# A change to a kernel

A Trainium2 kernel in raw Bass. Each change is traced through the code before it is run; then its result is given, and at the end why.

## The inputs

From the reference program:

~~~python
kernel_name = 'mk_decoder_preln_d2_seqx_r8_85d0f6'
~~~

The reference program's inputs, by name, type and shape:

~~~text
x: float32 [4, 256, 256]
ctx_512: float32 [4, 256, 64]
mask_SxS2_bk1: bool [256, 256]
mask_BxS2_bf0: bool [4, 256]
L0_attn_Wq: float32 [3, 256, 256]
L0_attn_Wk: float32 [3, 256, 256]
L0_attn_Wv: float32 [3, 256, 256]
L0_attn_fc_w: float32 [256, 256]
L0_attn_fc_b: float32 [256]
L0_xattn_W_k: float32 [64, 64]
L0_xattn_b_k: float32 [64]
L0_xattn_ln_gamma: float32 [256]
L0_xattn_ln_beta: float32 [256]
L0_ffn_W_up: float32 [16, 448, 256]
L0_ffn_W_gate: float32 [16, 448, 256]
L0_ffn_W_down: float32 [16, 256, 448]
L0_ffn_gate_inp: float32 [16, 256]
L1_attn_Wq: float32 [256, 256]
L1_attn_Wk: float32 [256, 256]
L1_attn_Wv: float32 [256, 256]
L1_attn_Wb: float32 [256, 16]
L1_attn_bb: float32 [16]
L1_attn_Wo: float32 [256, 256]
L1_xattn_Wq: float32 [64, 64]
L1_xattn_bq: float32 [64]
L1_xattn_Wk: float32 [64, 64]
L1_xattn_bk: float32 [64]
L1_ffn_gate_w: float32 [256, 64]
L1_ffn_gate_proj: float32 [64, 256, 96]
L1_ffn_up_proj: float32 [64, 256, 96]
L1_ffn_down_proj: float32 [64, 96, 256]
~~~

## The kernel

This version passes the check below. Parts that the changes do not touch are left out, as marked.

~~~python
from contextlib import ExitStack
import numpy as np
import concourse.bass as bass
from concourse import mybir
F32 = mybir.dt.float32
F32R = mybir.dt.float32r
BF16 = mybir.dt.bfloat16
F16 = mybir.dt.float16
I32 = mybir.dt.int32
U8 = mybir.dt.uint8
ALU = mybir.AluOpType
ACT = mybir.ActivationFunctionType
AX = mybir.AxisListType
P = 128
B, S, C = 4, 256, 256
# ... lines 16 to 51 left out
def rsqrt(dve, link, out, v, t):
    link(dve.tensor_scalar(t.bitcast(I32), v.bitcast(I32), 1, None, ALU.logical_shift_right))
    link(dve.tensor_scalar(out.bitcast(I32), t.bitcast(I32), -1.0, float(0x5F3759DF), ALU.mult, ALU.add))
    for _ in range(3):
        link(dve.tensor_tensor(t, out, out, ALU.mult))
        link(dve.tensor_tensor(t, t, v, ALU.mult))
        link(dve.tensor_scalar(t, t, -0.5, 1.5, ALU.mult, ALU.add))
# ... lines 59 to 61 left out
        last = pe.matmul(out, stationary[a], moving[b], start=start and n == 0, stop=stop and n == 2,
                         skip_group_check=True)
    return last
def prologue(nc, k, io, norm):
    ctx = k.ctx
    sb = lambda name, shape, dt: ctx.enter_context(nc.sbuf_tensor(name, shape, dt))
    sem = lambda name: stage_semaphore(nc, k, name)
# ... lines 69 to 184 left out
class LayerNorm:
    def __init__(self, nc, k, name):
        sem = lambda what: stage_semaphore(nc, k, f"{name}_{what}")
# ... lines 188 to 190 left out
    def normalise(self, dve):
# ... lines 192 to 200 left out
        link(dve.tensor_scalar(k.ln_v[:], mv[:, :, 1], LN_EPS, None, ALU.add))
# ... lines 202 to 249 left out
def attention0(nc, k, io):
    sem = lambda what: stage_semaphore(nc, k, f"a0_{what}")
    with ExitStack() as own:
# ... lines 253 to 269 left out
        with nc.Block() as block:
# ... lines 271 to 274 left out
            def _(pool):
                pool.wait_ge(bias_in, 16)
                for t in range(TILES):
                    last = pool.tensor_tensor(k.x[:, t, :], k.x[:, t, :], fcb[:], ALU.add)
                last.then_inc(biased, 1)
            @block.tensor
            def _(pe):
# ... lines 282 to 290 left out
                def attend(n):
                    b, h = its[n]
                    pe.wait_ge(e_low, n + 1)
                    pe.wait_ge(v_done, n + 1)
                    if h == 0 and b >= 2:
                        pe.wait_ge(added, b - 1)
                    for q in range(TPB):
                        for m in range(TPB):
                            last = split_matmul(pe, k.ps[:, b % 2, q * C:(q + 1) * C],
                                                [t[:, n % 2, m, q * P:(q + 1) * P] for t in e],
                                                [t[:, n % 2, m, :] for t in v],
                                                start=h == 0 and q == 0 and m == 0,
                                                stop=h == AH - 1 and m == TPB - 1)
                    last.then_inc(summed, 1)
                pe.wait_ge(y_low, len(y_jobs))
                for n, (b, h) in enumerate(its):
# ... lines 307 to 326 left out
                    if n >= 1:
                        attend(n - 1)
                attend(len(its) - 1)
# ... lines 330 to 349 left out
            def _(dve):
# ... lines 351 to 356 left out
                def add(b):
                    dve.wait_ge(summed, AH * (b + 1))
                    if b == 0:
                        dve.wait_ge(biased, 1)
                    xb = k.x[:, b * TPB:(b + 1) * TPB, :]
                    dve.tensor_tensor(xb, k.ps[:, b % 2, :].rearrange("p (t c) -> p t c", t=TPB), xb, ALU.add)\
                       .then_inc(added, 1)
# ... lines 364 to 370 left out
                for n, (b, h) in enumerate(its):
# ... lines 372 to 388 left out
                    if h == 0 and b >= 1:
                        add(b - 1)
                add(B - 1)
def cross0(nc, k, io, weights):
    sem = lambda what: stage_semaphore(nc, k, f"x0_{what}")
    with ExitStack() as own:
# ... lines 395 to 407 left out
        with nc.Block() as block:
# ... lines 409 to 442 left out
            def _(dve):
                link = make_link(dve, step)
                for b in range(B):
                    tok = slice(b * S, (b + 1) * S)
                    dve.tensor_tensor(p32[:, :, tok], k.xt[0][:, :, tok].bitcast(F32), k.xt[1][:, :, tok].bitcast(F32),
                                      ALU.add).then_inc(whole, 1)
# ... lines 449 to 457 left out
                link(dve.tensor_scalar(k.ln_v[:], k.ln_mv[:, :, 1], 1e-6, None, ALU.add))
# ... lines 459 to 466 left out
                link(dve.tensor_tensor(sim[:], sim[:], whole_row(beta), ALU.add))
                dve.tensor_reduce(nmax[:], sim[:], AX.X, ALU.max, negate=True).then_inc(ready, 1)
                for t in range(TILES):
                    dve.wait_ge(exped, t + 1)
                    link(dve.reciprocal(rden[:, t:t + 1], den[:, t:t + 1]))
                    dve.scalar_tensor_tensor(out=k.x[:, t, :], in0=sim[:, t, :], scalar=rden[:, t:t + 1],
                                             in1=k.x[:, t, :], op0=ALU.mult, op1=ALU.add).then_inc(added, 1)
                dve.wait_ge(added, TILES)
def top_weights(dve, link, k, logits, r, chosen, width, top, wait_exp, signal_exp):
    for t in range(TILES):
        last = dve.max(r.top8[:, t, :], logits[:, t, 0:width])
# ... lines 478 to 484 left out
        last = dve.match_replace(chosen[:, t, :], r.top8[:, t, :], logits[:, t, :], -r.least)
# ... lines 486 to 489 left out
    link(dve.tensor_reduce(r.sum[:], r.w[:], AX.X, ALU.add))
# ... lines 491 to 497 left out
class Experts0Weights:
    def __init__(self, nc, k, io, own):
        sem = lambda what: stage_semaphore(nc, k, f"e0_{what}")
# ... lines 501 to 528 left out
def experts0(nc, k, io, weights):
    sem = lambda what: stage_semaphore(nc, k, f"e0_{what}")
    with ExitStack() as own:
# ... lines 532 to 548 left out
        with nc.Block() as block:
# ... lines 550 to 620 left out
            def _(dve):
# ... lines 622 to 632 left out
                with dve.Fori(0, PAIRS) as pair:
# ... lines 634 to 641 left out
                    for t in range(TILES):
                        dve.wait_ge(down_product, 8 * pair + t + 17)
                        for e in range(2):
                            last = dve.scalar_tensor_tensor(
                                out=k.x[:, t, :], in0=k.ps[:, 4 + 2 * (t % 2) + e, 0:C],
                                scalar=r.w[:, t, bass.ds(2 * pair + e, 1)], in1=k.x[:, t, :], op0=ALU.mult, op1=ALU.add)
# ... lines 648 to 651 left out
HN, HD = 16, 16
# ... lines 653 to 659 left out
def attention1(nc, k, io):
    sem = lambda what: stage_semaphore(nc, k, f"a1_{what}")
    with ExitStack() as own:
# ... lines 663 to 678 left out
        e_turned, et_out, s_ready, s_turn, s_out = (sem("e_turned"), sem("et_out"), sem("s_ready"), sem("s_turn"),
                                                    sem("s_out"))
# ... lines 681 to 683 left out
        r_product, r_ready, u_product, u_out = sem("r_product"), sem("r_ready"), sem("u_product"), sem("u_out")
        o_product, o_ready, o_turned, ot_out, wo_product, added = (sem("o_product"), sem("o_ready"), sem("o_turned"),
# ... lines 686 to 691 left out
        with ExitStack() as first:
# ... lines 693 to 704 left out
                    sp.dma_start(w32[:, :, at:at + n], m.rearrange("(k p) n -> p k n", p=P)).then_inc(w_in, 16)
                    at += n
                sp.dma_start(tables[:], io["rope"].rearrange("(t p) a d -> p t a d", p=P)).then_inc(w_in, 16)
                sp.dma_start(bb[:], io["a1_bb"].rearrange("(a n) -> a n", a=1).broadcast_to([P, HN])).then_inc(w_in, 16)
                sp.dma_start(wo[:], io["a1_wo"].rearrange("(k p) n -> p k n", p=P)).then_inc(w_in, 16)
            def prepare(pool):
                pool.memset(identb[:], 0.0).then_inc(const_set, 1)
                pool.memset(mask[KK][:], 0.0).then_inc(const_set, 1)
                pool.memset(mask[QK][:], 0.0).then_inc(const_set, 1)
                pool.memset(not_first[:], 1.0).then_inc(const_set, 1)
                pool.memset(inv[:], 0.0).then_inc(const_set, 1)
                pool.wait_ge(const_set, 5)
                pool.affine_select(out=identb[:], in_=identb[:], compare_op=ALU.not_equal, fill=1.0, base=0,
                                   pattern=[[-1, P]], channel_multiplier=1).then_inc(const_set, 1)
                for kind, op in ((KK, ALU.is_gt), (QK, ALU.is_ge)):
                    pool.affine_select(out=mask[kind][:], in_=mask[kind][:], compare_op=op, fill=MASKED, base=0,
                                       pattern=[[-1, P]], channel_multiplier=1).then_inc(const_set, 1)
                pool.affine_select(out=not_first[:], in_=not_first[:], compare_op=ALU.is_gt, fill=0.0, base=0,
                                   pattern=[[P, TPB]], channel_multiplier=1).then_inc(const_set, 1)
                pool.affine_select(out=inv[:], in_=inv[:], compare_op=ALU.not_equal, fill=1.0, base=0,
                                   pattern=[[1, BLOCK], [-1, BLOCK]], channel_multiplier=0).then_inc(const_set, 1)
                pool.wait_ge(w_in, 16 * 7)
                pool.tensor_tensor(w[0][:], w32[:], k.one[:].rearrange("p (a c) -> p a c", a=1)
                                   .broadcast_to([P, KC, NW + VB]), ALU.mult).then_inc(w_split, 1)
                pool.wait_ge(w_split, 1)
                pool.tensor_tensor(w[1][:], w32[:], w[0][:].bitcast(F32), ALU.subtract).then_inc(w_split, 1)
            layernorm(nc, k, "ln3", fetch, prepare)
            with nc.Block() as block:
                @block.gpsimd
                def _(pool):
                    for t in range(TILES):
                        pool.wait_ge(rope_b, t + 1)
                        pool.tensor_tensor(qk[:, t, :, :, :].rearrange("p a h d -> p (a h) d"), ra[:, t % 2, :, :],
                                           rb[:, t % 2, :, :], ALU.add).then_inc(rotated, 1)
                @block.tensor
                def _(pe):
                    pe.wait_ge(w_split, 2)
                    for t in range(TILES):
                        if t >= 2:
                            pe.wait_ge(rope_b, t - 1)
                            pe.wait_ge(v_out, t - 1)
                        for at, n, bank in ((0, NW, 0), (NW, VB, 1)):
                            for c in range(KC):
                                last = split_matmul(pe, k.ps[:, 2 * (t % 2) + bank, 0:n],
                                                    [x[:, c, t * P:(t + 1) * P] for x in k.xt],
                                                    [x[:, c, at:at + n] for x in w], start=c == 0, stop=c == KC - 1)
                        last.then_inc(projected, 1)
                @block.scalar
                def _(act):
                    for t in range(TILES):
                        act.wait_ge(projected, t + 1)
                        act.activation(v[:, t, :, :].rearrange("p h d -> p (h d)"),
                                       k.ps[:, 2 * (t % 2) + 1, 0:HN * HD], ACT.Copy)
                        act.activation(beta[:, t, :], k.ps[:, 2 * (t % 2) + 1, HN * HD:VB], ACT.Copy).then_inc(v_out, 1)
                @block.vector
                def _(dve):
                    for t in range(TILES):
                        x = k.ps[:, 2 * (t % 2), :].rearrange("p (h d) -> p h d", d=HD)
                        table = lambda n, a, z: tables[:, t % TPB, n:n + 1, a:z].broadcast_to([P, 2 * HN, z - a])
                        dve.wait_ge(projected, t + 1)
                        if t >= 2:
                            dve.wait_ge(rotated, t - 1)
                        dve.tensor_tensor(ra[:, t % 2, :, :], x, table(0, 0, HD), ALU.mult)
                        dve.tensor_tensor(rb[:, t % 2, :, 0:8], x[:, :, 8:16], table(1, 0, 8), ALU.mult)
                        dve.tensor_tensor(rb[:, t % 2, :, 8:16], x[:, :, 0:8], table(1, 8, 16), ALU.mult)\
                           .then_inc(rope_b, 1)
                    dve.wait_ge(v_out, TILES)
                    dve.tensor_tensor(beta[:], beta[:], bb[:].rearrange("p (a h) -> p a h", a=1).broadcast_to([P, TILES, HN]),
                                      ALU.add)
        slots = tmp("slots", [P, 3, HN, SLOT], F32)
        lt = [tmp(f"lt{m}", [P, GROUPS, S], F32R) for m in range(3)]
        nmax = tmp("nmax", [P, 2, B, HN, TPB], F32)
        den = tmp("den", [P, 2, B, HN, TPB], F32)
        rden = tmp("rden", [P, HN, TPB], F32)
        srow = tmp("srow", [P, B, HN, TPB], F32)
        s_turned = tmp("s_turned", [HN * TPB, P], F32)
        s_blk = tmp("s_blk", [P, BLOCK], F32)
        e = tmp("e", [P, 2, 2, E1COLS], F32)
        dg = tmp("dg", [P, HN, TPB, BLOCK], F32)
        blk = tmp("blk", [P, BLOCK, BLOCK], F32)
# ... lines 785 to 792 stand in the diff
        pair_of = lambda b, n: (PAIRS1 * b + n, n // (HN // 2), 2 * (n % (HN // 2)))
        OWN = {12: range(1, 8), 13: range(8, 11), 14: range(11, 14), 15: range(14, 17)}
# ... lines 795 to 800 stand in the diff
                pool.memset(slots[:, :, :, 3 * HD:SLOT], 0.0).then_inc(pads, 1)
                def slots_low(b, t):
                    pool.wait_ge(slot_high, TPB * b + t + 1)
                    for which, type_, at in ((0, LQ, 2), (1, LK, 2), (1, RK, 1)):
                        last = pool.tensor_tensor(
                            slots[:, type_, :, at * HD:(at + 1) * HD], qk[:, TPB * b + t, which, :, :],
                            slots[:, LQ if which == 0 else LK, :, 0:HD], ALU.subtract)
                    last.then_inc(slot_done, 1)
                def diagonal(b, n):
                    at, kind, head = pair_of(b, n)
                    pool.wait_ge(exped, at + 1)
                    if n == 0 and b >= 1:
                        pool.wait_ge(de_out, 16 * 8 * b)
                    for q in range(P // BLOCK):
                        for t in range(TPB):
                            col = (2 * P if t else 0) + BLOCK * q
                            rows = slice(BLOCK * q, BLOCK * (q + 1))
                            pool.tensor_copy(dg[rows, head:head + 2, t, :], e[rows, at % 2, :, col:col + BLOCK])\
                                .then_inc(diag_out, 1)
                for b in range(B):
                    if b == 0:
                        slots_low(0, 0)
                    slots_low(b, 1)
                    for n in range(HN // 2):
                        diagonal(b, n)
                    if b + 1 < B:
                        slots_low(b + 1, 0)
            @block.sync
            def _(sp):
                for b in range(B):
                    sp.wait_ge(diag_out, 8 * (HN // 2) * (b + 1))
                    for t in range(TPB):
                        for q in range(P // BLOCK):
                            sp.dma_start(de[b, :, t, q, :, :].rearrange("h r c -> r h c"),
                                         dg[BLOCK * q:BLOCK * (q + 1), :, t, :]).then_inc(de_out, 16)
                    sp.wait_ge(de_out, 16 * 8 * (b + 1))
                    if b >= 1:
                        sp.wait_ge(inverted, b)
                    sp.dma_start(blk[:].rearrange("p r c -> p (r c)"),
                                 de[b].rearrange("h t q r c -> (h t q) (r c)")).then_inc(blk_in, 16)
                    sp.wait_ge(s_out, b + 1)
                    sp.dma_start(ds[b], s_turned[:]).then_inc(ds_out, 16)
                    sp.wait_ge(ds_out, 16 * (b + 1))
                    sp.dma_start(s_blk[:], ds[b].rearrange("a (q r) -> (a q) r", q=P // BLOCK)).then_inc(s_in, 16)
                    sp.wait_ge(inverted, b + 1)
                    sp.dma_start(dy[b].rearrange("h t q c r -> (h t q) (c r)"),
                                 inv[:].rearrange("p c r -> p (c r)")).then_inc(dy_out, 16)
                    sp.wait_ge(dy_out, 16 * (b + 1))
                    if b >= 2:
                        sp.wait_ge(u_product, 8 * (b - 1))
                    for t in range(TPB):
                        for q in range(P // BLOCK):
                            sp.dma_start(xt[b % 2][BLOCK * q:BLOCK * (q + 1), t, :, :],
                                         dy[b, :, t, q, :, :].rearrange("h c r -> c h r")).then_inc(xt_in[b % 2], 16)
            @block.tensor
            def _(pe):
                def turn_slots(b, f):
                    t, type_, part = f // 6, f // 2 % 3, f % 2
                    if f < 2:
                        if b >= 1:
                            pe.wait_ge(et_out, 2 * PAIRS1 * b)
                    else:
                        pe.wait_ge(a_out[f % 2], 6 * b + f // 2)
                    pe.wait_ge(slot_done, TPB * b + t + 1)
                    for g in range(4):
                        last = pe.transpose(k.ps[:, 4 + f % 2, g * P:(g + 1) * P],
                                            slots[:, type_, :, :].rearrange("p h s -> p (h s)")
                                            [:, (4 * part + g) * P:(4 * part + g + 1) * P], k.ident[:])
                    last.then_inc(a_turned, 1)
                def scores(b, n):
                    at, kind, head = pair_of(b, n)
                    if at >= 2:
                        pe.wait_ge(exped, at - 1)
                    if n == 0:
                        for parity in range(2):
                            pe.wait_ge(a_out[parity], 6 * (b + 1))
                    left = lt[LK if kind == KK else LQ]
                    for i in range(2):
                        g, rows = (head + i) // 2, slice(SLOT * i, SLOT * i + 3 * HD)
                        bank = k.ps[:, 2 * (at % 2) + i, :]
                        pe.matmul(bank[:, 0:P], left[rows, g, 0:P], lt[RK][rows, g, 0:P], start=True, stop=False,
                                  skip_group_check=True)
                        pe.matmul(bank[:, P:E1COLS], left[rows, g, P:S], lt[RK][rows, g, 0:S], start=False, stop=False,
                                  skip_group_check=True)
                    for i in range(2):
                        bank = k.ps[:, 2 * (at % 2) + i, :]
                        for col in (0, 2 * P):
                            last = pe.matmul(bank[:, col:col + P], identb[:], mask[kind][:], start=False, stop=True,
                                             skip_group_check=True)
                    last.then_inc(scored, 1)
                def turn_e(b, n):
                    at, kind, head = pair_of(b, n)
                    pe.wait_ge(exped, at + 1)
                    for i in range(2):
                        m = 2 * at + i
                        if n == 0:
                            pe.wait_ge(a_out[i], 6 * (b + 1))
                        else:
                            pe.wait_ge(et_out, m - 1)
                        for g in range(3):
                            last = pe.transpose(k.ps[:, 4 + i, g * P:(g + 1) * P],
                                                e[:, at % 2, i, g * P:(g + 1) * P], k.ident[:])
                        last.then_inc(e_turned, 1)
                def turn_s(b):
                    pe.wait_ge(s_ready, b + 1)
                    if b >= 2:
                        pe.wait_ge(added, b - 1)
                    pe.transpose(k.ps[0:HN * TPB, 7, 0:P], srow[:, b, :, :].rearrange("p h t -> p (h t)"), k.ident[:])\
                      .then_inc(s_turn, 1)
                def solve_rest(b, s):
                    t, q = s // 4, s % 4
                    rows = slice(BLOCK * q, BLOCK * (q + 1))
                    if s == 0:
                        return
                    pe.wait_ge(u_out, 8 * b + s)
                    for h in range(HN):
                        terms = []
                        if t == 1:
                            terms.append((et[KK][b % 2][:, h, P + BLOCK * q:P + BLOCK * (q + 1)], u[:, 0, h, :]))
                        if q > 0:
                            col = (2 * P if t else 0) + BLOCK * q
                            terms.append((et[KK][b % 2][0:BLOCK * q, h, col:col + BLOCK], u[0:BLOCK * q, t, h, :]))
                        for n, (left, right) in enumerate(terms):
                            last = pe.matmul(k.ps[rows, 6, h * HD:(h + 1) * HD], left, right, start=n == 0,
                                             stop=n == len(terms) - 1, skip_group_check=True)
                    last.then_inc(r_product, 1)
                def solve_block(b, s):
                    t, q = s // 4, s % 4
                    rows = slice(BLOCK * q, BLOCK * (q + 1))
                    if s == 0:
                        pe.wait_ge(xt_in[b % 2], 16 * 8 * (b // 2 + 1))
                        pe.wait_ge(et_out, 2 * PAIRS1 * b + HN)
                        if b >= 1:
                            pe.wait_ge(u_out, 8 * b)
                            pe.wait_ge(o_product, b)
                    else:
                        pe.wait_ge(r_ready, 7 * b + s)
                    for h in range(HN):
                        right = v[rows, TPB * b, h, :] if s == 0 else rhs[rows, h, :]
# ... lines 940 to 951 stand in the diff
                        out = k.ps[:, 7, 256 + h * HD:256 + (h + 1) * HD]
# ... lines 953 to 959 stand in the diff
                        for t in range(TPB):
                            last = pe.transpose(k.ps[:, 7, (c * TPB + t) * P:(c * TPB + t + 1) * P],
                                                o[:, t, :, :].rearrange("p h d -> p (h d)")[:, c * P:(c + 1) * P], k.ident[:])
                    last.then_inc(o_turned, 1)
                def project(b):
                    pe.wait_ge(ot_out, b + 1)
                    for t in range(TPB):
                        for c in range(KC):
                            last = pe.matmul(k.ps[:, 7, t * C:(t + 1) * C], ot[:, c, t * P:(t + 1) * P], wo[:, c, :],
                                             start=c == 0, stop=c == KC - 1, skip_group_check=True)
                    last.then_inc(wo_product, 1)
# ... lines 971 to 987 stand in the diff
                            solve_rest(back, row)
                        if front < B and n >= 1:
# ... lines 990 to 995 stand in the diff
                        turn_e(front, PAIRS1 - 1)
            @block.scalar
            def _(act):
                def slots_high(b, t):
                    if b + t > 0:
                        act.wait_ge(a_turned, 12 * b + 6 * t)
                    for which, type_, stride in ((0, LQ, 1), (1, LK, 1), (1, RK, 2)):
                        out = slots[:, type_, :, 0:3 * HD].rearrange("p h (a d) -> p h a d", a=3)[:, :, 0:stride + 1:stride, :]
                        last = act.activation(out.bitcast(F32R), qk[:, TPB * b + t, which, :, :]
                                              .rearrange("p h (a d) -> p h a d", a=1).broadcast_to([P, HN, 2, HD]),
                                              ACT.Copy)
                    last.then_inc(slot_high, 1)
                def exps(b, n):
                    at, kind, head = pair_of(b, n)
                    act.wait_ge(maxed, 2 * (at + 1))
                    if at >= 2:
                        act.wait_ge(e_turned, 2 * (at - 1))
                        if (at - 2) % PAIRS1 < HN // 2:
                            last_b, last_n = (at - 2) // PAIRS1, (at - 2) % PAIRS1
                            act.wait_ge(diag_out, 8 * (HN // 2 * last_b + last_n + 1))
                    for i in range(2):
                        bank = k.ps[:, 2 * (at % 2) + i, :]
                        for t, cols in ((0, slice(0, P)), (1, slice(P, E1COLS))):
                            last = act.activation(e[:, at % 2, i, cols], bank[:, cols], ACT.Exp,
                                                  bias=nmax[:, kind, b, head + i, t:t + 1],
                                                  accum_out=den[:, kind, b, head + i, t:t + 1])
                    last.then_inc(exped, 1)
                def out_e(b, n):
                    at, kind, head = pair_of(b, n)
                    if b >= 2 and n % 8 == 0:
                        act.wait_ge(o_product, b - 1)
                    for i in range(2):
                        act.wait_ge(e_turned, 2 * at + i + 1)
                        act.activation(et[kind][b % 2][:, head + i, :], k.ps[:, 4 + i, 0:E1COLS], ACT.Copy)\
                           .then_inc(et_out, 1)
                def out_slots(b, f):
                    t, type_, part = f // 6, f // 2 % 3, f % 2
                    if b >= 1 and f == 1:
                        act.wait_ge(scored, PAIRS1 * b)
                    act.wait_ge(a_turned, 12 * b + f + 1)
                    act.activation(lt[type_][:, 4 * part:4 * part + 4, t * P:(t + 1) * P],
                                   k.ps[:, 4 + f % 2, :].rearrange("p (g c) -> p g c", g=4), ACT.Copy)\
                       .then_inc(a_out[1], 1)
                act.wait_ge(pads, 1)
                slots_high(0, 0)
                for it in range(B + 2):
                    front, done = it, it - 2
# ... lines 1043 to 1056 stand in the diff
                        if n == 10:
                            act.wait_ge(s_turn, front + 1)
# ... lines 1059 to 1065 stand in the diff
            def _(dve):
                link = make_link(dve, step)
                def out_slots(b, f):
                    t, type_, part = f // 6, f // 2 % 3, f % 2
                    if b >= 1 and f == 0:
                        dve.wait_ge(scored, PAIRS1 * b)
                    dve.wait_ge(a_turned, 12 * b + f + 1)
                    dve.tensor_copy(lt[type_][:, 4 * part:4 * part + 4, t * P:(t + 1) * P],
                                    k.ps[:, 4 + f % 2, :].rearrange("p (g c) -> p g c", g=4)).then_inc(a_out[0], 1)
                def maxima(b, n):
                    at, kind, head = pair_of(b, n)
                    dve.wait_ge(scored, at + 1)
                    pair = k.ps[:, 2 * (at % 2):2 * (at % 2) + 2, :]
                    for t, cols in ((0, slice(0, P)), (1, slice(P, E1COLS))):
                        dve.tensor_reduce(nmax[:, kind, b, head:head + 2, t], pair[:, :, cols], AX.X, ALU.max, negate=True)\
                           .then_inc(maxed, 1)
                def factors(b):
                    dve.wait_ge(exped, PAIRS1 * b + HN // 2)
                    link(dve.reciprocal(rden[:], den[:, KK, b, :, :]))
                    s = srow[:, b, :, :]
                    link(dve.tensor_tensor(s, rden[:], beta[:, TPB * b:TPB * (b + 1), :].rearrange("p t h -> p h t"),
                                           ALU.mult))
                    dve.tensor_tensor(s, s, not_first[:].rearrange("p (a t) -> p a t", a=1).broadcast_to([P, HN, TPB]),
                                      ALU.mult).then_inc(s_ready, 1)
                def invert(b, rows):
                    if rows[0] == 1:
                        dve.wait_ge(blk_in, 16 * (b + 1))
                        dve.wait_ge(s_in, 16 * (b + 1))
                        if b >= 1:
                            dve.wait_ge(dy_out, 16 * b)
                    for r in rows:
                        terms = prod[:, 0:r * r].rearrange("p (c j) -> p c j", c=r)
                        link(dve.scalar_tensor_tensor(out=terms, in0=inv[:, 0:r, 0:r], scalar=s_blk[:, r:r + 1],
                                                      in1=blk[:, r:r + 1, 0:r].broadcast_to([P, r, r]),
                                                      op0=ALU.mult, op1=ALU.mult))
                        last = dve.tensor_reduce(inv[:, 0:r, r], terms, AX.X, ALU.add, negate=True)
                        if r == BLOCK - 1:
                            last.then_inc(inverted, 1)
                        else:
                            link(last)
                def right_side(b, s):
                    t, q = s // 4, s % 4
                    rows = slice(BLOCK * q, BLOCK * (q + 1))
# ... lines 1109 to 1114 stand in the diff
                    dve.tensor_tensor(rhs[rows, :, :], v[rows, TPB * b + t, :, :], rhs[rows, :, :], ALU.subtract)\
                       .then_inc(r_ready, 1)
                def out_u(b, s):
                    t, q = s // 4, s % 4
                    rows = slice(BLOCK * q, BLOCK * (q + 1))
                    dve.wait_ge(u_product, 8 * b + s + 1)
                    dve.tensor_copy(u[rows, t, :, :].rearrange("p h d -> p (h d)"), k.ps[rows, 6, 256:512])\
                       .then_inc(u_out, 1)
                def weigh_o(b):
                    link(dve.reciprocal(rden[:], den[:, QK, b, :, :]))
                    dve.wait_ge(o_product, b + 1)
                    if b >= 1:
                        dve.wait_ge(o_turned, b)
                    for t in range(TPB):
                        last = dve.tensor_tensor(o[:, t, :, :], k.ps[:, 7, t * 256:(t + 1) * 256].rearrange("p (h d) -> p h d", h=HN),
                                                 rden[:, :, t:t + 1].broadcast_to([P, HN, HD]), ALU.mult)
                    last.then_inc(o_ready, 1)
                def add(b):
                    dve.wait_ge(wo_product, b + 1)
                    xb = k.x[:, TPB * b:TPB * (b + 1), :]
                    dve.tensor_tensor(xb, k.ps[:, 7, :].rearrange("p (t c) -> p t c", t=TPB), xb, ALU.add).then_inc(added, 1)
                for it in range(B + 2):
                    front, back, done = it, it - 1, it - 2
# ... lines 1138 to 1149 stand in the diff
                        if front < B:
# ... lines 1151 to 1156 stand in the diff
                            invert(front, OWN[n])
                        if 0 <= back < B and n in BEFORE:
                            invert(back, BEFORE[n])
def cross1(nc, k, io, weights):
    sem = lambda what: stage_semaphore(nc, k, f"x1_{what}")
    with ExitStack() as own:
        tmp = lambda name, shape, dt: own.enter_context(nc.sbuf_tensor(f"x1_{name}", shape, dt))
        scores = tmp("scores", [P, TILES, S], F32)
        query_mask = tmp("query_mask", [P, TPB, S], U8)
        key_mask = tmp("key_mask", [P, B, S], U8)
        masked = tmp("masked", [P, TILES, S], F32)
        nmax = tmp("nmax", [P, TILES], F32)
        den = tmp("den", [P, TILES], F32)
        loaded, step, ready, exped = sem("loaded"), sem("step"), sem("ready"), sem("exped")
        with nc.Block() as block:
            @block.sync
            def _(sp):
                sp.dma_start(scores[:], k.scores_x).then_inc(loaded, 16)
                sp.dma_start(query_mask[:], io["x1_mask"].rearrange("(t p) s -> p t s", p=P)).then_inc(loaded, 16)
                sp.dma_start(key_mask[:], io["x1_pad"].rearrange("(a b) s -> a b s", a=1).broadcast_to([P, B, S]))\
                  .then_inc(loaded, 16)
                weights.fetch_first(sp)
            @block.gpsimd
            def _(pool):
                weights.prepare(pool)
            @block.scalar
            def _(act):
                for t in range(TILES):
                    act.wait_ge(ready, t // TPB + 1)
                    act.activation(scores[:, t, :], scores[:, t, :], ACT.Exp, bias=nmax[:, t:t + 1]).then_inc(exped, 1)
            @block.vector
            def _(dve):
                link = make_link(dve, step)
                dve.wait_ge(loaded, 48)
                for b in range(B):
                    last = dve.tensor_tensor(masked[:, TPB * b:TPB * (b + 1), :], query_mask[:],
                                             key_mask[:, b:b + 1, :].broadcast_to([P, TPB, S]), ALU.max)
                link(last)
                for b in range(B):
                    tiles = slice(TPB * b, TPB * (b + 1))
                    link(dve.tensor_tensor(scores[:, tiles, :], scores[:, tiles, :], k.xn[:, tiles, :], ALU.mult))
                    link(dve.scalar_tensor_tensor(out=scores[:, tiles, :], in0=masked[:, tiles, :], scalar=MASKED,
                                                  in1=scores[:, tiles, :], op0=ALU.mult, op1=ALU.add))
                    dve.tensor_reduce(nmax[:, tiles], scores[:, tiles, :], AX.X, ALU.max, negate=True).then_inc(ready, 1)
                for t in range(TILES):
                    dve.wait_ge(exped, t + 1)
                    link(dve.scalar_tensor_tensor(out=scores[:, t, :], in0=masked[:, t, :], scalar=0.5, in1=scores[:, t, :],
                                                  op0=ALU.is_lt, op1=ALU.mult, accum_out=den[:, t:t + 1]))
                    link(dve.reciprocal(den[:, t:t + 1], den[:, t:t + 1]))
                    last = dve.scalar_tensor_tensor(out=k.x[:, t, :], in0=scores[:, t, :], scalar=den[:, t:t + 1],
                                                    in1=k.x[:, t, :], op0=ALU.mult, op1=ALU.add)
                link(last)
E1, H1, TOP1 = 64, 96, 8
CHUNKS = E1 * H1 // P
WCOLS = 2 * C + C
RING = 4
class Experts1Weights:
    def __init__(self, nc, k, io, own):
        sem = lambda what: stage_semaphore(nc, k, f"e1_{what}")
        tmp = lambda name, shape, dt: own.enter_context(nc.sbuf_tensor(f"e1_{name}", shape, dt))
        self.k, self.router, self.source = k, io["e1_router"], io["e1_w"]
        self.gate_w = tmp("gate_w", [P, KC, E1], F32)
        self.gate_s = [tmp(f"gate_s{s}", [P, KC, E1], F32R) for s in range(2)]
        self.spread = tmp("spread", [P, CHUNKS * P], F16)
        self.staged = tmp("staged", [P, RING, WCOLS], F32)
        self.w = tmp("wb", [P, RING, WCOLS], BF16)
        self.gate_in, self.gate_split, self.spread_set = sem("gate_in"), sem("gate_split"), sem("spread_set")
        self.weights_in = [sem(f"weights_in{j}") for j in range(RING)]
        self.cast_done = sem("cast_done")
    def fetch(self, sp, i, j):
        sp.dma_start(self.staged[:, j, :], self.source[RING * i + j]).then_inc(self.weights_in[j], 16)
    def cast(self, pool, j):
        pool.tensor_tensor(self.w[:, j, :], self.staged[:, j, :], self.k.one[:].broadcast_to([P, WCOLS]), ALU.mult)\
            .then_inc(self.cast_done, 1)
    def fetch_first(self, sp):
        sp.dma_start(self.gate_w[:], self.router.rearrange("(k p) e -> p k e", p=P)).then_inc(self.gate_in, 16)
        for j in range(RING):
            self.fetch(sp, 0, j)
    def prepare(self, pool):
        spread = self.spread
# ... lines 1237 to 1257 left out
def experts1(nc, k, io, out, weights):
    sem = lambda what: stage_semaphore(nc, k, f"e1_{what}")
    with ExitStack() as own:
# ... lines 1261 to 1283 left out
        with nc.Block() as block:
# ... lines 1285 to 1364 left out
            def _(dve):
# ... lines 1366 to 1369 left out
                dve.tensor_tensor(xb[:], k.xt[0][:].bitcast(F32), k.xt[1][:].bitcast(F32), ALU.add).then_inc(x_cast, 1)
# ... lines 1371 to 1393 left out
                for t in range(TILES):
                    link(dve.tensor_copy(ob[:, t, :], k.ps[:, 4 + t // 2, (t % 2) * C:(t % 2 + 1) * C]))
                    dve.tensor_tensor(k.x[:, t, :], k.x[:, t, :], ob[:, t, :], ALU.add).then_inc(rounded, 1)
# ... lines 1397 to 1502 left out
~~~

## The check

Each version is built for the chip and then run in the instruction-level simulator with its race detector on. The run must end, and the outputs must be finite and agree with the reference within bounds. A version can fail by a data race, a semaphore race, a deadlock, NaN or inf, wrong values, a read of memory that it has not written, or a refusal by the build. The simulator fills memory that was never written with NaN and refuses most reads of bytes that still belong to an earlier tile. The race detector takes semaphore waits and drains, with what follows from them, as order. Queue order serves between TensorE's matmuls and transposes, except in the row-tile case below; on another engine it does not order a compute instruction's write after an earlier compute instruction's read, whatever the distance. It also counts as data races, when nothing orders them, two engines on one PSUM bank and 32-partition quadrant, reads included; two matmuls from different row tiles of one tiling mode into one bank and quadrant; and two Pool instructions in which different Q7 cores both read or both write the same 16 partitions, the cores being counted from each operand's start partition. A wait on an engine's compute instruction covers its earlier compute instructions. Most reads of SBUF or PSUM bytes last written under another tensor's name are refused, padding included.

## Change 1, to the kernel above

~~~diff
--- before.py
+++ after.py
@@ -785,8 +785,8 @@
         prod = tmp("prod", [P, BLOCK * BLOCK], F32)
         u = tmp("u", [P, TPB, HN, HD], F32)
         o = tmp("o", [P, TPB, HN, HD], F32)
+        rhs = o[:, 0, :, :]
         ot = tmp("ot", [P, KC, S], F32)
-        rhs = ot[:, 0, :].rearrange("p (h d) -> p h d", h=HN)
         et = [[tmp(f"et{kind}{j}", [P, HN, E1COLS], F32) for j in range(2)] for kind in range(2)]
         xt = [tmp(f"xtri{j}", [P, TPB, HN, BLOCK], F32) for j in range(2)]
         PAIRS1 = HN
@@ -795,6 +795,8 @@
         IN_TURNS = {2: range(17, 18), 4: range(18, 20), 6: range(20, 21), 8: range(21, 22), 10: range(22, 23)}
         BEFORE = {0: range(23, 25), 1: range(25, 27), 2: range(27, 29), 3: range(29, 31), 4: range(31, 32)}
         SOLVE = {n: n - 7 for n in range(7, 15)}
+        ATTEND = {0: range(0, 3), 1: range(3, 6), 2: range(6, 9), 3: range(9, 12), 4: range(12, 14), 5: range(14, 16)}
+        WEIGH_O, TURN_O, OUT_O, PROJECT, ADD = 6, 6, 7, 8, 9
         with nc.Block() as block:
             @block.gpsimd
             def _(pool):
@@ -940,12 +942,13 @@
                         last = pe.matmul(k.ps[rows, 6, 256 + h * HD:256 + (h + 1) * HD], xt[b % 2][rows, t, h, :], right,
                                          start=True, stop=True, skip_group_check=True)
                     last.then_inc(u_product, 1)
-                def attend(b):
-                    pe.wait_ge(u_out, 8 * (b + 1))
-                    pe.wait_ge(et_out, 2 * PAIRS1 * (b + 1))
-                    if b + 1 < B:
-                        pe.wait_ge(s_out, b + 2)
-                    for h in range(HN):
+                def attend(b, heads):
+                    if heads[0] == 0:
+                        pe.wait_ge(u_out, 8 * (b + 1))
+                        pe.wait_ge(et_out, 2 * PAIRS1 * (b + 1))
+                        if b + 1 < B:
+                            pe.wait_ge(s_out, b + 2)
+                    for h in heads:
                         a = et[QK][b % 2]
                         pe.matmul(k.ps[:, 7, h * HD:(h + 1) * HD], a[:, h, 0:P], u[:, 0, h, :], start=True, stop=True,
                                   skip_group_check=True)
@@ -953,7 +956,8 @@
                         pe.matmul(out, a[:, h, P:2 * P], u[:, 0, h, :], start=True, stop=False, skip_group_check=True)
                         last = pe.matmul(out, a[:, h, 2 * P:3 * P], u[:, 1, h, :], start=False, stop=True,
                                          skip_group_check=True)
-                    last.then_inc(o_product, 1)
+                    if heads[-1] == HN - 1:
+                        last.then_inc(o_product, 1)
                 def turn_o(b):
                     pe.wait_ge(o_ready, b + 1)
                     for c in range(KC):
@@ -971,17 +975,13 @@
                 pe.wait_ge(const_set, 10)
                 for it in range(B + 2):
                     front, back, done = it, it - 1, it - 2
-                    if done >= 0:
-                        attend(done)
                     for f in range(12):
                         if front < B:
                             turn_slots(front, f)
-                        if done >= 0 and f == 3:
-                            turn_o(done)
-                        if done >= 0 and f == 5:
-                            project(done)
                     for n in range(PAIRS1):
                         row = SOLVE[n] if 0 <= back < B and n in SOLVE else -1
+                        if done >= 0 and n == PROJECT:
+                            project(done)
                         if front < B:
                             scores(front, n)
                         if row >= 0:
@@ -990,6 +990,10 @@
                             turn_e(front, n - 1)
                         if row >= 0:
                             solve_block(back, row)
+                        if done >= 0 and n in ATTEND:
+                            attend(done, ATTEND[n])
+                        if done >= 0 and n == TURN_O:
+                            turn_o(done)
                         if front < B and n == 10:
                             turn_s(front)
                     if front < B:
@@ -1043,14 +1047,14 @@
                     for f in range(1, 12, 2):
                         if front < B:
                             out_slots(front, f)
-                        if done >= 0 and f == 3:
+                        if front < B and f == 5:
+                            slots_high(front, 1)
+                    for n in range(PAIRS1):
+                        if done >= 0 and n == OUT_O:
                             act.wait_ge(o_turned, done + 1)
                             act.activation(ot[:].rearrange("p c s -> p (c s)"), k.ps[:, 7, :], ACT.Copy).then_inc(ot_out, 1)
-                        if front < B and f == 5:
-                            slots_high(front, 1)
-                    if front >= B:
-                        continue
-                    for n in range(PAIRS1):
+                        if front >= B:
+                            continue
                         exps(front, n)
                         if n >= 1:
                             out_e(front, n - 1)
@@ -1059,7 +1063,8 @@
                             if front >= 1:
                                 act.wait_ge(ds_out, 16 * front)
                             act.activation(s_turned[:], k.ps[0:HN * TPB, 7, 0:P], ACT.Copy).then_inc(s_out, 1)
-                    out_e(front, PAIRS1 - 1)
+                    if front < B:
+                        out_e(front, PAIRS1 - 1)
                     if front + 1 < B:
                         slots_high(front + 1, 0)
             @block.vector
@@ -1109,6 +1114,8 @@
                     if s == 0:
                         return
                     dve.wait_ge(r_product, 7 * b + s)
+                    if s == 1 and b >= 1:
+                        dve.wait_ge(o_turned, b)
                     f = srow[rows, b, :, t:t + 1].broadcast_to([BLOCK, HN, HD])
                     link(dve.tensor_tensor(rhs[rows, :, :], k.ps[rows, 6, 0:HN * HD].rearrange("p (h d) -> p h d", h=HN), f,
                                            ALU.mult))
@@ -1138,12 +1145,8 @@
                     for f in range(0, 12, 2):
                         if front < B:
                             out_slots(front, f)
-                        if done >= 0 and f == 0:
-                            weigh_o(done)
                         if 0 <= back < B and f in IN_TURNS:
                             invert(back, IN_TURNS[f])
-                    if done >= 0:
-                        add(done)
                     for n in range(PAIRS1):
                         if 0 <= back < B and n - 1 in SOLVE:
                             out_u(back, SOLVE[n - 1])
@@ -1151,6 +1154,10 @@
                             maxima(front, n)
                         if 0 <= back < B and n in SOLVE:
                             right_side(back, SOLVE[n])
+                        if done >= 0 and n == WEIGH_O:
+                            weigh_o(done)
+                        if done >= 0 and n == ADD:
+                            add(done)
                         if front < B and n == 9:
                             factors(front)
                         if front < B and n in OWN:
~~~

### Trace

1. The diff, hunk by hunk.
 - Allocation: `rhs` moves from `ot[:, 0, :]` to `o[:, 0, :, :]`, shape [P, HN, HD], F32.
 - Schedule constants: `ATTEND` maps n = 0..5 to heads 0-2, 3-5, 6-8, 9-11, 12-13 and 14-15; `WEIGH_O, TURN_O, OUT_O, PROJECT, ADD = 6, 6, 7, 8, 9`.
 - PE `attend(b, heads)`: the waits on `u_out`, `et_out` and `s_out` come only with head 0, and `o_product` is incremented only with head 15. It writes bank 7.
 - PE driver: attend, turn_o and project leave the head of the iteration and the f loop for n = 0..5, 6 and 8.
 - ACT driver: the `ot` copy of bank 7 moves to n = 7, and `out_e(front, PAIRS1 - 1)` is now guarded by `front < B`.
 - DVE `right_side`: added wait `o_turned >= b` at s == 1.
 - DVE driver: `weigh_o` moves to n = 6 and `add` to n = 9.

2. New alias. Could `rhs` overwrite `o` while PE still transposes it? The first write of `rhs` for batch b comes at s = 1, n = 8, after `dve.wait_ge(o_turned, b)`. With b = back = done + 1 that is the turn_o(done) of the same iteration. In the other direction, weigh_o in the next iteration writes `o` after `o_product >= b + 1`. Those matmuls follow solve_block(…, 7) in the PE queue, and matmuls complete in program order (TensorE page of the Trainium skill). Rows of `rhs` are written from bank 6 before solve_block reads them. The alias holds, in bytes and in name.

3. `ot`. ACT writes it at n = 7 after `o_turned >= done + 1`. The previous project(done - 1) stands before that turn_o in the PE queue, so its reads are finished. No alias remains on it.

4. Bank 7. Does attend(done) start while add(done - 1) or the s_turned copy still reads the bank? For b + 1 < B the wait `s_out >= b + 2` covers the copy, and turn_s itself waited for `added` when b >= 2. For b = 3 no `s_out` wait applies, but `u_out >= 32` comes from out_u(3, 7), issued by DVE at n = 15 of it = 4, after add(2) at n = 9. Turn_s(front) at n = 10 waits `added >= front - 1`, which add(done) at n = 9 supplies. These accesses are ordered.

5. `rden`. weigh_o reads it at n = 6 and factors writes it at n = 9. Queue order alone would not count on DVE. Between them, add waits `wo_product`, which PE reaches only after `o_ready` and `ot_out`; that closes it where front < B.

6. Delayed attend and the `et` buffers. `attend` reads `et[QK][b % 2]`, and front = done + 2 has the same parity, so ACT's out_e(front, ·) writes the same pair of buffers. The guard is in unchanged code:
`if b >= 2 and n % 8 == 0: act.wait_ge(o_product, b - 1)`.
So no data race arises, but the guard now demands a completed attend(done). At it = 2 (front = 2, back = 1, done = 0), out_e(2, 0) waits `o_product >= 1`. The only increment is `if heads[-1] == HN - 1: last.then_inc(o_product, 1)`, reached by PE at n = 5. Can PE get to n = 5 without out_e(2, 0)?

7. PE, it = 2, by hand.
 - n = 0: scores(2, 0), at = 32; it waits `exped >= 31`, met by batch 1. Then attend(0, heads 0-2). Its waits are `u_out >= 8`, `et_out >= 32` and `s_out >= 2`, all supplied by iterations 0 and 1.
 - n = 1: scores(2, 1) waits `exped >= 32`, met. turn_e(2, 0) takes the n == 0 arm, with `exped >= 33` and `a_out[i] >= 18`; both can be met. attend(0, heads 3-5).
 - n = 2: scores(2, 2), at = 34, waits `exped >= 33`, met by exps(2, 0). Next, turn_e(2, 1): at = 33, `exped >= 34`, then for i = 0, m = 66, `pe.wait_ge(et_out, m - 1)`, so `et_out >= 65`.

8. ACT, it = 2, by hand. `et_out` stands at 64 after batches 0 and 1 (16 pairs times 2, twice). n = 0: exps(2, 0), at = 32, waits for e_turned 62 and then increments `exped` to 33. n = 1: exps(2, 1) waits `e_turned >= 64`, which the closing turn_e of batch 1 gives, and `exped` goes to 34. Then out_e(2, 0) meets `b >= 2 and n % 8 == 0` and waits `o_product >= 1`. Increment 65 of `et_out` belongs to the activation that follows this wait. The queue is in order, so no later ACT instruction can supply it.

9. Is there any way out? Another source of `et_out` would have to be an increment outside out_e; the printed code has none. Another source of `o_product` would have to be outside attend, and none is printed either. When PE stops inside turn_e(2, 1), only heads 0..5 of attend(0) have been issued. The left-out line just before `turn_e(front, n - 1)` cannot put attend ahead of it, because the added attend call stands after `solve_block(back, row)` in the same trip. Even an attend at n = 2 ahead of turn_e would issue only heads 6-8. The Trainium skill lets TensorE pull only LDWEIGHTS ahead, with matmuls staying in program order, so head 15 cannot overtake.

10. Did the old order avoid this? There attend(done) ran at the top of the iteration, before turn_slots, so `o_product` reached 1 before ACT came to out_e(2, 0). The cycle is new: PE waits for `et_out` 65 from ACT, and ACT waits for `o_product` 1 from PE.

11. Remaining places, briefly. In right_side, `o_turned` at s = 1 needs turn_o at n = 6, earlier than PE's n = 8. The ACT copy at n = 7 needs the same, and project at n = 8 needs `ot_out` from n = 7. Taken alone, none of these closes a cycle. Iterations 0 and 1 have done < 0, so their order is unchanged apart from the alias, whose wait at back = 1 belongs to it = 2.

12. Weighing. The alias, bank 7, `ot` and `rden` are ordered by the lines quoted. The cycle in steps 7 to 9 depends on no timing: with B = 4, front = 2 always arrives, and both queues stop there. Nothing found earlier gives a race or a refusal by the build. The forecast is that the run stops in the third iteration of attention1, with PE on `et_out >= 65` and ACT on `o_product >= 1`.

Verdict before the run: it deadlocks (chance of passing: 3 in 100).

### Result

The version deadlocked.

~~~text
DeadlockException: Deadlock detected!
simulate(): machine quiescent with 58 timeline(s) still parked — deadlock:
  core 0 I-3909: parked on SemWait { wait: SyncWait { sync_type: semaphore, id: 189, ant_name: Some("a1_exped"), wait_mode: sem_ge_imm, wait_value: Some(35), wait_reg: None }, receive_overhead_ns: 35 }
  core 0 I-4088: parked on SemWait { wait: SyncWait { sync_type: semaphore, id: 201, ant_name: Some("a1_inverted"), wait_mode: sem_ge_imm, wait_value: Some(2), wait_reg: None }, receive_overhead_ns: 0 }
  core 0 I-5318: parked on SemWait { wait: SyncWait { sync_type: semaphore, id: 193, ant_name: Some("a1_et_out"), wait_mode: sem_ge_imm, wait_value: Some(65), wait_reg: None }, receive_overhead_ns: 29 }
[cut]
~~~

## Trying a fix

Steps 7 to 9 found it: `a1_et_out` 65 is PE's wait in `turn_e(2, 1)`. ACT's `o_product` wait is not shown; the message is cut. At n = 0 that guard protects no QK buffer; `e_turned` already orders KK reuse. The patch leaves it at n = 8.

~~~diff
--- before.py
+++ after.py
@@ -1027,5 +1027,5 @@
                 def out_e(b, n):
                     at, kind, head = pair_of(b, n)
-                    if b >= 2 and n % 8 == 0:
+                    if b >= 2 and n == HN // 2:
                         act.wait_ge(o_product, b - 1)
                     for i in range(2):
~~~

ACT can now supply `et_out` 65, so PE reaches head 15 at n = 5. ACT asks for `o_product` only in `out_e(front, 8)`, called at n = 9, before any write to `et[QK]`. For `et[KK]`, the wait on `e_turned` follows `turn_e(b, 0)`, queued after `solve_rest(b - 2, 7)`. No count changes. The risk is a hidden second cycle or race in left-out code; the printed waits at n = 6 to 10 close none. Chance of passing: 90 in 100.

The patched version passed the check.

The run confirms that the guard at n = 0 closed the cycle, and that the `e_turned` waits suffice there; the patched version was not run on a chip. The patch cures the fault and adds no order: `out_e(b, 8)` keeps the wait on `o_product` for `et[QK]`. It gives up no overlap and no part of the change.

## Why change 1 failed

The rule comes from the code's waits and in-order queues: a wait must not stand ahead of work that its own signal needs. The Trainium skill's PSUM page gives ScalarE strict FIFO, its TensorE page gives matmuls program order. Before the change, `attend(done)` stood ahead of `turn_slots` and signalled before ACT's guard mattered. A chip would hang on the same cycle (not run).

The trace in hindsight. The forecast was right, by the real cause. Steps 7 and 8 decided it.

Step 6 is too coarse in "writes the same pair of buffers": `attend` reads one buffer, `et[QK][b % 2]`, while `out_e(2, 0)` to `out_e(2, 7)` write `et[KK][0]`. The guard at n = 0 was therefore stricter than `attend` needs, which the trace missed. Step 6 is false in "the guard now demands a completed attend(done)": the guard demanded that before the change too, and only the place of the signal in PE's queue is new.

Step 9 is false in "The left-out line just before `turn_e(front, n - 1)`": the line there is printed, `if front < B and n >= 1:`. Its conclusion stands.

The patched version keeps the alias, the `ot` move and the bank 7 order, so its pass supports steps 2 to 5 in the simulator.

To carry over. When a block that signals a semaphore is moved later into a loop, find every wait on that semaphore in the other queues and check that the signal does not sit behind something those queues supply only after that wait. Check too which buffer each such wait really protects.
